# A change to a kernel

A Trainium2 kernel in Tile. Each change is traced through the code before it is run; then its result is given, and at the end why.

## The inputs

The reference program's inputs, by name, type and shape:

~~~text
L0_attn_X: float32 [2, 2048, 512]
L0_attn_ln_g: float32 [512]
L0_attn_ln_b: float32 [512]
L0_attn_Wq: float32 [512, 512]
L0_attn_bq: float32 [512]
L0_attn_Wk: float32 [512, 512]
L0_attn_bk: float32 [512]
L0_attn_Wv: float32 [512, 512]
L0_attn_bv: float32 [512]
L0_attn_Wo: float32 [512, 512]
L0_attn_bo: float32 [512]
L0_ffn_gate_up_packed: int32 [2816, 64]
L0_ffn_gate_up_scales: float16 [4, 2816]
L0_ffn_down_packed: int32 [512, 176]
L0_ffn_down_scales: float16 [11, 512]
~~~

## The kernel

This version passes the check below. Parts that the changes do not touch are left out, as marked.

~~~python
import math
from contextlib import ExitStack
from itertools import accumulate
import concourse.bass as bass
import concourse.tile as tile
from concourse import mybir
from concourse.masks import make_identity
from concourse._compat import with_exitstack
F32 = mybir.dt.float32
F32R = mybir.dt.float32r
F16 = mybir.dt.float16
BF16 = mybir.dt.bfloat16
FP8 = mybir.dt.float8e4
I32 = mybir.dt.int32
AF = mybir.ActivationFunctionType
ALU = mybir.AluOpType
AX = mybir.AxisListType
PSUM = bass.MemoryType.PSUM
DRAM = bass.MemoryType.DRAM
P = 128
D = 512
TB = 512
NB, S = 2, 2048
NT = NB * S
NBLK = NT // TB
NH, DH = 16, 32
NHG = 4
I = 1408
NIT = I // P
NOT = 2 * NIT
NG = D // P
LN_EPS = 1e-5
RMS_EPS = 1e-6
NEG = -1e30
NJ = S // TB
FIRST_A = 5
@with_exitstack
def macaron(ctx, tc, x, ln_g, ln_b, Wq, bq, Wk, bk, Wv, bv, Wo, bo,
# ... lines 39 to 41 left out
    outf = out.rearrange("b s d -> (b s) d")
    const = ctx.enter_context(tc.tile_pool(name="const", bufs=1))
    dram = ctx.enter_context(tc.tile_pool(name="dram", bufs=1, space=DRAM))
    sb = ctx.enter_context(tc.tile_pool(name="sb", bufs=1))
    x1_d = dram.tile([NT, D], F32, name="x1_d")
    wd_d = dram.tile([(NIT + 1) // 2, P, 4, D], F32, name="wd_d")
    q_d = dram.tile([NB, NH, 96, S], F32, name="q_d")
    k_d = dram.tile([NB, NH, 98, S], F32, name="k_d")
    v_d = dram.tile([NT, D], F32, name="v_d")
    rec_d = dram.tile([NB * NHG * NJ, 4, TB], F32, name="rec_d")
    av_d = dram.tile([2, D, NT], F32, name="av_d")
    SLOTS = dict(kt=6, u=10, ea=2, eh=3, ex=2)
    def quad(tag, name, dt=F32R):
        return sb.tile([P, 4, TB], dt, name=name, tag=tag, bufs=SLOTS[tag])
    def duo(tag, name, dt=F32):
        return sb.tile([P, 2, TB], dt, name=name, tag=tag, bufs=SLOTS[tag])
    def small(shape, name, dt=F32, bufs=4):
        return sb.tile(shape, dt, name=name, tag=name, bufs=bufs)
    def scratch(name):
        return sb.tile([P, 2, P], F32, name=name, tag="scratch", bufs=1)
    def row(src):
        t = sb.tile([P, D], F32, name="row", tag="row", bufs=1)
        nc.sync.dma_start(out=t, in_=src.rearrange("(o d) -> o d", o=1).broadcast_to([P, D]))
        return t
    ident = const.tile([P, P], F32, name="ident")
    make_identity(nc, ident)
    ident_b = const.tile([P, P], BF16, name="ident_b")
    make_identity(nc, ident_b)
    ones32 = const.tile([P, DH], F32, name="ones32")
    nc.vector.memset(ones32, 1.0)
    mhalf = const.tile([P, 1], F32, name="mhalf")
    nc.vector.memset(mhalf, -0.5)
    mask_qk = const.tile([P, TB], BF16, name="mask_qk")
# ... lines 75 to 77 left out
    mask_kq = const.tile([P, P], BF16, name="mask_kq")
    nc.vector.memset(mask_kq, 0.0)
    nc.gpsimd.affine_select(out=mask_kq, in_=mask_kq, pattern=[[1, P]], base=0,
                            channel_multiplier=-1, compare_op=ALU.is_ge, fill=NEG)
    v_gu = const.tile([P, NG, 2 * I], F32R, name="v_gu")
    s_gu = const.tile([P, NOT, NG], F32, name="s_gu")
    s_dn = const.tile([P, 4, NIT], F32, name="s_dn")
    prev = {}
    nosync = mybir.DependencyInfo(mybir.DependencyClass.NoSync, mybir.DependencyReason.DATA)
    def pin(eng, bi):
        if eng in prev:
            tc.add_manual_dep(bi.ins, prev[eng].name, nosync, reason="order")
        prev[eng] = bi.ins
    def mm(ps, lhsT, rhs, start, stop):
        pin('pe', nc.tensor.matmul(out=ps, lhsT=lhsT, rhs=rhs, start=start, stop=stop))
    def tr(ps, src, idn):
        pin('pe', nc.tensor.transpose(ps, src, idn))
    def load(out, in_):
        bi = nc.sync.dma_start(out=out, in_=in_)
        if 'pe' in prev:
            tc.add_manual_dep(bi.ins, prev['pe'].name, nosync, reason="slot")
    def run_all(gen):
        for _ in gen:
            pass
    def unpack(w4, t1, t2, by):
        shl, shr, band, bor = (ALU.logical_shift_left, ALU.logical_shift_right,
                               ALU.bitwise_and, ALU.bitwise_or)
        _, t, g, _ = w4.shape
# ... lines 106 to 117 left out
    def dequant(pp, wd, ready, after_first):
        W = sb.tile([P, 2048], I32, name="W", tag="u", bufs=SLOTS["u"])
        Wd = sb.tile([P, 2048], I32, name="Wd", tag="u", bufs=SLOTS["u"])
        tmp = sb.tile([P, 2048], I32, name="tmp", tag="u", bufs=SLOTS["u"])
        hf = sb.tile([P, 4096], F16, name="hf", tag="u", bufs=SLOTS["u"])
        sc = sb.tile([P, 4096], F16, name="sc", tag="u", bufs=SLOTS["u"])[:NG, :2 * I]
        scp = sb.tile([P, 4096], F16, name="scp", tag="u", bufs=SLOTS["u"])[:NG, :2 * I]
# ... lines 125 to 131 left out
        def load_w(a, b):
            for part in range(2):
                for h in range(2):
                    o = part * NIT
                    nc.sync.dma_start(out=w[64 * h:64 * h + 64, o + a:o + b],
                                      in_=src[h][:, o + a:o + b])
# ... lines 138 to 147 left out
        pss = pp.tile([P, 1024], F16, name="pss", tag="mm")
# ... lines 149 to 151 left out
        for c, its in enumerate(chunks):
# ... lines 153 to 158 left out
            if c == 0:
                yield
                psd = pp.tile([P, 1024], F16, name="psd", tag="mm")
# ... lines 162 to 170 left out
            for k, it in enumerate(its):
                for part in range(2):
                    pt = pp.tile([P, 4, P], F32, name="pt", tag="mm")
# ... lines 174 to 178 left out
                pt = pp.tile([P, 4, P], F32, name="pt", tag="mm")
# ... lines 180 to 193 left out
    def ln_scale(xs, double):
        st = small([P, 6], "st")
        nc.vector.bn_stats(st, xs)
        mv = small([P, 2], "mv")
        nc.vector.bn_aggr(mv, st)
        var = mv[:, 1:2]
        ve = small([P, 1], "ve")
        nc.vector.tensor_scalar(ve, var, LN_EPS, None, ALU.add)
        r1 = small([P, 1], "r1")
        nc.gpsimd.tensor_tensor(r1, ve, mhalf, ALU.pow)
        if not double:
            return mv, r1
        v2 = small([P, 1], "v2")
        nc.vector.tensor_tensor(v2, r1, r1, ALU.mult)
        nc.vector.tensor_scalar(v2, v2, var, LN_EPS, ALU.mult, ALU.add)
        r2 = small([P, 1], "r2")
        nc.gpsimd.tensor_tensor(r2, v2, mhalf, ALU.pow)
        nc.vector.tensor_tensor(r2, r2, r1, ALU.mult)
        return mv, r2
    def prep(ps, xs, res, tag="u", affine=None, before=None, last=False):
        hi, lo = quad(tag, "xhi"), quad(tag, "xlo")
        res += [hi, lo]
        xns = []
        def norm(s):
            x_ = xs(s)
            mv, r = ln_scale(x_, affine is not None)
            if affine is not None:
                xn = dst = srcv = x_
            else:
                if s % 2 == 0:
                    xns.append(duo("ex", "xn"))
                xn = xns[s // 2][:, s % 2, :]
                dst = xn.rearrange("p (g h b) -> p g h b", g=NG, h=2)
                srcv = x_.rearrange("p (g b h) -> p g h b", g=NG, h=2)
            nc.vector.tensor_scalar(dst, srcv, mv[:, 0:1], r, ALU.subtract, ALU.mult)
            return xn
        def trans(s, xn):
            c = slice(s * P, (s + 1) * P)
            pt = ps()
            pt = pt.rearrange("p (g t) -> p g t", t=P)
            for g in range(NG):
                tr(pt[:, g, :], xn[:, g * P:(g + 1) * P], ident)
                if g < NG - 1:
                    yield
            src = pt
            if affine is not None:
                gT, bT = affine
                src = xn.rearrange("p (g t) -> p g t", t=P)
                for g in range(NG):
                    nc.vector.tensor_scalar(src[:, g, :], pt[:, g, :], gT[:, g:g + 1],
                                            bT[:, g:g + 1], ALU.mult, ALU.add)
            nc.scalar.activation(hi[:, :, c], src, AF.Copy)
            eng = nc.vector if affine is None else nc.gpsimd
            eng.tensor_tensor(lo[:, :, c], src, hi[:, :, c].bitcast(F32), ALU.subtract)
            yield
        ready = []
        for s in range(4):
            if before is not None:
                yield from before(s)
            ready.append((s, norm(s)))
            yield
            if not last and s >= 2:
                yield from trans(*ready.pop(0))
        for r in ready:
            yield from trans(*r)
    def filler(gen, total, slots, start=0):
        state = [gen, -start, 0]
        def step(all_=False):
            state[1] += 1
            while state[0] is not None and (all_ or state[2] * (slots - start) < total * state[1]):
                state[2] += 1
                try:
                    next(state[0])
                except StopIteration:
                    state[0] = None
        return step
    def blk(t, b, s):
        return t[b * TB + s * P:b * TB + (s + 1) * P, :]
    def load_x(src, b):
        xt = quad("u", "xt", F32)
        for s in range(4):
            load(xt[:, s, :], blk(src, b, s))
        return xt
    LAG = 2
    AFTER = 12
    X_AT = 32
    X7_AT = 24
    QS = 8
    QS0 = 4
    EW = nc.gpsimd
    EV = nc.vector
    WSLOT = 84, 60
    X0_AT = 28
    DN_SPLIT = (2, 1, 2, 1, 2, 1, 2, 1)
    def ffn_stream(pp, pd, wd, blocks, first, dst, fill, weights=None, after=None):
        pend = []
        def down(b, it, hp, xt, dn):
            wh, wl = (wd[it // 2][:, 2 * (it % 2) + i, :] for i in range(2))
            for s in range(4):
                c = slice(s * P, (s + 1) * P)
                if it == 0:
                    dn.append(pd.tile([P, D], F32, name=f"dn{s}", tag=f"dn{s}"))
                mm(dn[s], hp[:, 0, c], wh, it == 0, False)
                yield
                mm(dn[s], hp[:, 0, c], wl, False, False)
                yield
                mm(dn[s], hp[:, 1, c], wh, False, it == NIT - 1)
                if it == NIT - 1:
                    ss = small([P, 1], "ss")
                    sq = scratch("sq").rearrange("p a b -> p (a b)").bitcast(BF16)
                    nc.scalar.activation(sq, dn[s], AF.Square, accum_out=ss)
                    nc.vector.tensor_scalar(ss, ss, 4.0 / D, 4.0 * RMS_EPS, ALU.mult, ALU.add)
                    rr = small([P, 1], "rr")
                    nc.gpsimd.tensor_tensor(rr, ss, mhalf, ALU.pow)
                    nc.vector.scalar_tensor_tensor(xt[:, s, :], in0=dn[s], scalar=rr,
                                                   in1=xt[:, s, :], op0=ALU.mult, op1=ALU.add)
                    nc.sync.dma_start(out=blk(dst, b, s), in_=xt[:, s, :])
                yield
        def advance(n):
            for _ in range(n):
                if next(pend[0], 1) == 1:
                    pend.pop(0)
                    return
        cur = first
        for b in blocks:
            xt, hi, lo = cur
            step, nxt = fill(b)
            dn = []
            for it in range(NIT):
                a = duo("ea", "a")
                drain = len(pend) >= LAG
                for part in range(2):
                    ot = it + part * NIT
                    acc = a[:, part, :]
                    for g in range(NG):
                        if weights and b == blocks[0]:
                            weights(it, 4 * part + g)
                        pg = pp.tile([P, TB], F32, name="pg", tag="mm")
                        w = v_gu[:, g, ot * P:(ot + 1) * P]
                        mm(pg, w, hi[:, g, :], True, False)
                        mm(pg, w, lo[:, g, :], False, True)
                        sg = s_gu[:, ot, g:g + 1]
                        if g == 0:
                            nc.scalar.activation(acc, pg, AF.Copy, scale=sg)
                        else:
                            nc.vector.scalar_tensor_tensor(acc, in0=pg, scalar=sg, in1=acc,
                                                           op0=ALU.mult, op1=ALU.add)
                        if drain:
                            advance(DN_SPLIT[4 * part + g])
                        step()
                    if part == 0:
                        nc.scalar.activation(acc, acc, AF.Silu)
                if drain:
                    assert next(pend[0], 1) == 1
                    pend.pop(0)
                h = a[:, 1, :]
                nc.gpsimd.tensor_tensor(h, a[:, 0, :], h, ALU.mult)
                hp = duo("eh", "hp", F32R)
                nc.scalar.activation(hp[:, 0, :], h, AF.Copy)
                nc.gpsimd.tensor_tensor(hp[:, 1, :], h, hp[:, 0, :].bitcast(F32), ALU.subtract)
                pend.append(down(b, it, hp, xt, dn))
            step(True)
            cur = nxt
        for g in pend:
            run_all(g)
            if after:
                for _ in range(AFTER):
                    next(after(cur))
        return cur
    gT, bT, bqT, bkT = (const.tile([P, NG], F32, name=n) for n in ("gT", "bT", "bqT", "bkT"))
    wd = [quad("kt", f"wd{i}") for i in range((NIT + 1) // 2)]
    ws = []
    def load_weight(W, eng, res, tag="u", raw_tag="u"):
        raw = quad(raw_tag, "raw", F32)
        load(raw, W.rearrange("(g p) d -> p g d", p=P))
        yield
        hi, lo = quad(tag, "whi"), quad(tag, "wlo")
        res.append((hi, lo))
        for g in range(NG):
            nc.scalar.activation(hi[:, g], raw[:, g], AF.Copy)
            eng.tensor_tensor(lo[:, g], raw[:, g], hi[:, g].bitcast(F32), ALU.subtract)
            yield
    def normed_x1(b):
        x_ = []
        for s in range(4):
            if s % 2 == 0:
                x_.append(duo("ex", "x1"))
            load(x_[-1][:, s % 2, :], blk(x1_d, b, s))
        return lambda s: x_[s // 2][:, s % 2, :]
    def qkv(b, hi, lo, new):
        bb, t0 = b // NJ, (b % NJ) * TB
        def three(ps, L, R):
            k = 0
            for x_, y_ in ((0, 0), (0, 1), (1, 0)):
                for g in range(NG):
                    mm(ps, L[x_](g), R[y_](g), k == 0, k == 3 * NG - 1)
                    k += 1
                    yield
        for w, bias in enumerate((bqT, bkT)):
            for f in range(4):
                ps = new()
                yield from three(ps, [lambda g, W=W: W[:, g, f * P:(f + 1) * P] for W in ws[w]],
                                 [lambda g, X=X: X[:, g, :] for X in (hi, lo)])
                q2 = duo("eh", "q2", F32R)
                qh, ql = q2[:, 0, :], q2[:, 1, :]
                nc.scalar.activation(qh, ps, AF.Identity, bias=bias[:, f:f + 1])
                nc.vector.scalar_tensor_tensor(ql, in0=ps, scalar=bias[:, f:f + 1],
                                               in1=qh.bitcast(F32), op0=ALU.add,
                                               op1=ALU.subtract)
                dst = (q_d, k_d)[w][bb, 4 * f:4 * f + 4, :, t0:t0 + TB]
                for src, r in ((qh, 0), (ql, 1), (qh, 2)) if w == 0 else \
                        ((qh, 0), (qh, 1), (ql, 2)):
                    nc.sync.dma_start(out=dst[:, 32 * r:32 * r + 32, :], in_=src.bitcast(F32))
        for s in range(4):
            ps = new()
            yield from three(ps, [lambda g, X=X: X[:, g, s * P:(s + 1) * P] for X in (hi, lo)],
                             [lambda g, W=W: W[:, g, :] for W in ws[2]])
            if s % 2 == 0:
                vt = duo("ea", "vt")
            nc.vector.tensor_tensor(vt[:, s % 2, :], ps, bvb, ALU.add)
            nc.sync.dma_start(out=blk(v_d, b, s), in_=vt[:, s % 2, :])
    blk0, x1_1, wv = [], [], []
    with tc.tile_pool(name="pp1", bufs=4, space=PSUM) as pp, \
            tc.tile_pool(name="pd1", bufs=1, space=PSUM) as pd:
        def ps1():
            return pp.tile([P, TB], F32, name="ps", tag="mm")
        def normed_x(b, nxt):
            if not nxt:
                nxt.append(load_x(xf, b))
            yield
            yield from prep(ps1, lambda s: nxt[0][:, s, :], nxt)
        def first_x1(x_, nxt):
            yield
            yield from prep(ps1, x_, nxt, affine=(gT, bT))
            x1_1.append(normed_x1(1))
            wv.append(load_weight(Wv, EV, ws, "u", "kt"))
            next(wv[0])
            yield
        def both(*fs):
            def step(all_=False):
                for f in fs:
                    f(all_)
            return step
        def fill1(b):
            nxt = []
            if b == 4:
                ones = duo("ea", "ones")
                nc.gpsimd.memset(ones, 1.0)
                for c in range(4):
                    nc.sync.dma_start(
                        out=k_d[:, :, 96:98, c * TB:(c + 1) * TB].rearrange("b h r t -> (b h) r t"),
                        in_=ones[:NB * NH])
            if 0 < b < NBLK - 1:
                nxt.append(load_x(xf, b + 1))
            step = filler(normed_x(b + 1, nxt), 21, 84, X_AT if b else X0_AT) \
                if b < NBLK - 1 else filler(first_x1(normed_x1(0), nxt), 22, 84, X7_AT)
            if b < NBLK - 2:
                return step, nxt
            w = filler(load_weight(Wq if b == NBLK - 2 else Wk, EW, ws), 5, *WSLOT)
            return both(w, step), nxt
        first = []
        ready = [0]
        dq = dequant(pp, wd, ready, lambda: first.append(load_x(xf, 0)))
        next(dq)
        for t, src in ((gT, ln_g), (bT, ln_b), (bqT, bq), (bkT, bk)):
            nc.sync.dma_start(out=t, in_=src.rearrange("(g p) -> p g", p=P))
        bvb = row(bv)
        run_all(prep(ps1, lambda s: first[0][:, s, :], first))
        def weights(it, slot):
            while ready[0] <= it:
                next(dq)
            if slot % 2 and ready[0] < min(it + 3, NIT):
                next(dq)
        def after1(halves):
            if not blk0:
                blk0.append(qkv(0, *halves, ps1))
                run_all(wv[0])
            return blk0[0]
        first = ffn_stream(pp, pd, wd, range(NBLK), first, x1_d, fill1, weights, after1)
        run_all(dq)
    scale = 1.0 / math.sqrt(DH)
    steps = [(b, hg, j) for b in range(NB) for hg in range(NHG) for j in range(NJ)]
    EARLY = 2
    ktiles, vtiles, qtiles = {}, {}, {}
    def load_qk(i):
        b, hg, j = steps[i]
        for tiles, src, tag in ((ktiles, k_d, "kt"), (qtiles, q_d, "kt" if i < EARLY else "u")):
            n = src.shape[2]
            t = quad(tag, "k" if src is k_d else "q")[:98]
            load(t[:n].bitcast(F32), src[b, 4 * hg:4 * hg + 4, :, j * TB:(j + 1) * TB]
                 .rearrange("h r t -> r h t"))
            tiles[steps[i]] = t
    def load_v(b, hg, i):
        t = sb.tile([P, 8, P], F32, name="v", tag="eh", bufs=SLOTS["eh"])
        load(t, v_d[b * S + i * 8 * P:b * S + (i + 1) * 8 * P, hg * P:(hg + 1) * P]
             .rearrange("(k p) d -> p k d", p=P))
        vtiles[b, hg, i] = t
    at = dict(pe=0.0, dve=0.0, act=0.0, pool=0.0)
    free = dict(pa=[0.0] * 3, st=[0.0] * 3)
    mode = [0]
    def spend(eng, cost, ready=0.0):
        at[eng] = max(at[eng], ready) + cost
        return at[eng]
    def pe_spend(cost, ready=0.0, tiled=False):
        if mode[0] and not tiled:
            cost += 87
        mode[0] = tiled
        return spend('pe', cost, ready)
    def ring(name, t):
        free[name] = free[name][1:] + [t]
    SUMS = {4: "0ppp", 8: "0ppdpppp", 12: "0ppdppddpppp", 16: "0ppdppddppdppppe"}
    LASTSUM = "0ddpddpddpddpddp"
    PRO_AT = 14
    DEN_LAG = 3
    MARGIN = 0.13
    AHEAD = 2
    RAMP = 0.2
    SLACK = 0.03
    def a_cost(w):
        return 65 + w * 1.04
    def st_cost(k, n):
        return 4 * max(min(TB, P * (n - k)), 256) / 2.4
    def pv_cost(k, n):
        return 87 + min(TB, P * (n - k)) / 0.6 * (1 + (SUMS[n][k] == 'd' and k > 0 and SUMS[n][k - 1] != 'd'))
    def share(costs):
        t = list(accumulate(costs, initial=0))
        return [x / t[-1] for x in t], t[-1]
    fa, ta = share(sum(4 * a_cost(P * (qs + 1)) + 4 * j * a_cost(TB) for qs in range(4))
                   for j in range(NJ))
    fb, tb = share(sum(st_cost(k, n) + pv_cost(k, n) for k in range(n))
                   for n in range(4, 4 * NJ + 4, 4))
    lead = max(fa[j + 1] - fb[j] for j in range(NJ)) + MARGIN
    def target(x):
        if x >= fb[NJ - 1]:
            return x + lead
        j = max(j for j in range(NJ - 1) if fb[j] <= x)
        y = [fa[j + 1] + RAMP, fa[j + 2] + RAMP]
        return min(y[0] + (y[1] - y[0]) * (x - fb[j]) / (fb[j + 1] - fb[j]), x + lead)
    psums = ctx.enter_context(ExitStack())
    psA = psums.enter_context(tc.tile_pool(name="psA", bufs=3, space=PSUM))
    def pass_a():
        todo = []
        cost = 0
        for i, (b, hg, j) in enumerate(steps):
            if EARLY < i + 1 < len(steps):
                load_qk(i + 1)
            qt = qtiles[b, hg, j]
            mx = small([P, 16, NJ], "mx", bufs=2)
            for h in range(4):
                for qs in range(4):
                    lq = qt[0:96, h, qs * P:(qs + 1) * P]
                    for c in range(j + 1):
                        w = TB if c < j else (qs + 1) * P
                        m = max(w, 256)
                        yield cost, free['pa'][0]
                        cost = a_cost(w)
                        pa = psA.tile([P, TB], F32, name="pa", tag="pa")
                        mm(pa[:, :m], lq, ktiles[b, hg, c][0:96, h, :m], True, True)
                        t = pe_spend(m / 2.4 + 3, free['pa'][0])
                        ring('pa', spend('dve', cost, t + 200) + 60)
                        mo = mx[:, 4 * h + qs, c:c + 1]
                        if c < j:
                            pin('dve', nc.vector.tensor_reduce(mo, pa, AX.X, ALU.max))
                        else:
                            pin('dve', nc.vector.tensor_tensor_reduce(
                                out=pa[:, :w], in0=pa[:, :w], in1=mask_qk[:, TB - w:],
                                scale=1.0, scalar=2 * NEG, op0=ALU.add, op1=ALU.max,
                                accum_out=mo))
                        if todo and next(todo[0], 1) == 1:
                            todo.pop(0)
            todo.append(put_max(qt, mx, j + 1))
        for g in todo:
            run_all(g)
    def put_max(qt, mx, nch):
        yield
        m = mx[:, :, 0]
        if nch > 1:
            m = small([P, 16], "m", bufs=2)
            pin('dve', nc.vector.tensor_reduce(m, mx[:, :, :nch], AX.X, ALU.max))
        for _ in range(4):
            yield
        pm = psA.tile([P, TB], F32, name="pm", tag="pa")
        tr(pm[0:16, 0:P], m, ident)
        ring('pa', pe_spend(110, free['pa'][0]) + 420)
        t = scratch("mm")[0:16].bitcast(F32R)
        ml, mh = t[:, 0, :], t[:, 1, :]
        mf = ml.bitcast(F32)
        pin('act', nc.scalar.activation(mf, pm[0:16, 0:P], AF.Copy, scale=-1.0))
        pin('act', nc.scalar.activation(mh, mf, AF.Copy))
        spend('act', 320, at['pe'] + 200)
        yield
        yield
        pin('dve', nc.vector.tensor_tensor(ml, mf, mh.bitcast(F32), ALU.subtract))
        spend('dve', 150)
        for r, t in ((96, mh), (97, ml)):
            nc.sync.dma_start(out=qt[r:r + 1].bitcast(F32)
                              .rearrange("o h (s q) -> o (h s) q", q=P),
                              in_=t.bitcast(F32))
    with tc.tile_pool(name="pp2", bufs=5, space=PSUM) as pp:
        def ps2():
            return pp.tile([P, TB], F32, name="ps", tag="mm")
        ga, ra = pass_a(), None
        cur = first
        slot = [0]
        pa_ = 0.0
        EARLY_N = sum(16 * (j + 1) for j in range(EARLY))
        na = 0
        def ahead(b):
            nonlocal ra, pa_, na
            if b >= FIRST_A:
                slot[0] += 1
                if na < EARLY_N and na * (NBLK - FIRST_A) * 144 < slot[0] * (EARLY_N + 1):
                    ra = next(ga)
                    pa_ += ra[0]
                    na += 1
        LOADS = (FIRST_A - 1, 40), (FIRST_A, 40), (NBLK - 1, 20)
        for b in range(NBLK):
            nxt = []
            step = lambda all_=False: None
            if b + 1 < NBLK:
                x_ = normed_x1(b + 1) if b else x1_1[0]
                step = filler(prep(ps2, x_, nxt, affine=(gT, bT)), 20, 134 if b else 144 - 4 * AFTER, QS if b else QS0)
            n = 0
            for _ in qkv(b, *cur, ps2) if b else blk0[0]:
                step()
                ahead(b)
                n += 1
                if (b, n) in LOADS:
                    load_qk(LOADS.index((b, n)))
            step(True)
            cur = nxt
    psB = psums.enter_context(tc.tile_pool(name="psB", bufs=3, space=PSUM))
    psC = psums.enter_context(tc.tile_pool(name="psC", bufs=1, space=PSUM))
    for e in at:
        at[e] = 0.0
    for r in free:
        free[r] = [0.0] * 3
    def den_mm(den, src, c, start, stop):
        for h in range(4):
            mm(den[h * 32:(h + 1) * 32, c:], ones32, src[:, h, c:], start, stop)
        pe_spend((TB - c) / 0.6 + 60, 0, True)
    def who(s, k):
        return LASTSUM[k] if s == steps[-1] else SUMS[4 * s[2] + 4][k]
    pos = [0]
    def pass_b():
        units = [(s, k) for s in steps for k in range(4 * (s[2] + 1))]
        state, done = {}, {}
        def scores(s, k, h):
            b, hg, j = s
            r = k - 4 * j
            q0 = P * max(r, 0)
            c0 = min(q0, TB - 256)
            m = 1 if c0 < 256 else 2
            if h % m:
                return
            kt, qt = ktiles[b, hg, k // 4], qtiles[s]
            if h == 0:
                state[s, k] = quad("u", "p", F32), q0
            p = state[s, k][0]
            st = psB.tile([P, TB], F32, name="st", tag="st")
            st = st[:, c0:].rearrange("p (o q) -> p o q", o=1) if m == 1 else \
                st.rearrange("p (o q) -> p o q", o=2)
            for i in range(m):
                mm(st[:, i, :], kt[:, h + i, (k % 4) * P:(k % 4 + 1) * P], qt[:, h + i, c0:],
                   i == 0, r < 0)
                t = pe_spend((TB - c0) / 2.4 + 3, free['st'][0])
            if r >= 0:
                mask = mask_kq.rearrange("p (o q) -> p o q", o=1).broadcast_to([P, m, P])
                mm(st[:, :, q0 - c0:q0 - c0 + P], ident_b, mask, False, True)
                t = pe_spend(107)
            t = spend('act', m * (TB - q0) * 0.833 + 52, t + 200)
            ring('st', t + 60)
            done[s, k] = t
            pin('act', nc.scalar.activation(p[:, h:h + m, q0:], st[:, :, q0 - c0:], AF.Exp,
                                            scale=scale))
        def finish(s, out, den, acc):
# ... lines 670 to 672 left out
            if new:
                den = psC.tile([P, TB], F32, name="den", tag="den")
# ... lines 675 to 705 left out
        for i, (s, k) in enumerate(units):
            pos[0] = i
            b, hg, j = s
            n = 4 * (j + 1)
            cost = pv_cost(k, n)
            nxt = units[i + AHEAD] if i + AHEAD < len(units) else None
            if nxt:
                cost += st_cost(nxt[1], 4 * nxt[0][2] + 4)
            for h in range(2):
                yield cost / 4, free['st'][0]
                if nxt:
                    scores(*nxt, h)
            if i == 0 or (j == NJ - 1 and k == 8 and i + 8 < len(units)):
                nb, nhg, _ = units[min(i, 1) * (i + 8)][0]
                load_v(nb, nhg, 0)
                load_v(nb, nhg, 1)
            if k == 0:
                av = psC.tile([P, TB], F32, name="av", tag="av")
                den, acc = None, None
            p, q0 = state.pop((s, k))
            ready = done.pop((s, k)) + 60
            yield 0, ready
            v = vtiles[b, hg, k // 8]
            for h in range(4):
                mm(av[h * 32:(h + 1) * 32, q0:], v[:, k % 8, h * 32:(h + 1) * 32],
                   p[:, h, q0:], k == 0, k == n - 1)
            pe_spend((TB - q0) / 0.6 + 60, ready, True)
            if k == 1 and late:
                next(late[-1])
# ... lines 735 to 742 left out
            elif how != "p":
                if group is None:
                    group = p, q0
                else:
                    g = group[0]
                    spend('dve', 60 + 4.17 * (TB - q0), at['pe'])
                    pin('dve', nc.vector.tensor_tensor(g[:, :, q0:], g[:, :, q0:], p[:, :, q0:],
                                                       ALU.add))
                if how == "e" or after != "d":
                    new = den is None
                    if new:
                        den = psC.tile([P, TB], F32, name="den", tag="den")
                    direct.append((i + (1 if group[0] is p or s == steps[-1] else DEN_LAG), den, *group, new, False))
                    group = None
            if k == n - 1:
                out_av = duo(("ea", "ex")[j % 2], "out_av", F32R)
                pin('act', nc.scalar.activation(out_av[:, 0, :].bitcast(F32), av, AF.Copy))
                spend('act', 478, at['pe'] + 200)
            for h in range(2, 4):
                yield cost / 4, free['st'][0]
                if nxt:
                    scores(*nxt, h)
            if how == "p":
                spend('pool', 105 + 8.5 * (TB - q0), at['pe'])
                pin('pool', nc.gpsimd.tensor_tensor(acc[:, :, q0:], acc[:, :, q0:],
                                                    p[:, :, q0:], ALU.add))
            if k == n - 1:
                late.append(finish(s, out_av, den, acc))
        while direct:
            den_mm(*direct.pop(0)[1:])
        for g in late:
            run_all(g)
    def load4(b):
        xt = quad("u", "xt", F32)
        for s in range(4):
            load(xt[:, s, :], blk(x1_d, b, s))
        at_ = [quad("u", "at") for _ in range(2)]
        for i in range(2):
            load(at_[i].bitcast(F32), av_d[i, :, b * TB:(b + 1) * TB]
                 .rearrange("(g p) t -> p g t", p=P))
        return xt, at_
    def prep4(b, ps_, eng, last=False):
        xt, at_ = load4(b)
        def oproj(s):
            eng.tensor_tensor(xt[:, s, :], xt[:, s, :], bob, ALU.add)
            ps = ps_()
            k = 0
            for a, w in ((0, 0), (0, 1), (1, 0)):
                for g in range(NG):
                    mm(ps, at_[a][:, g, s * P:(s + 1) * P], wo[w][:, g, :], k == 0, k == 11)
                    k += 1
                    if k < 12:
                        yield
            nc.vector.tensor_tensor(xt[:, s, :], xt[:, s, :], ps, ALU.add)
            yield
        nxt = [xt]
        return prep(ps_, lambda s: xt[:, s, :], nxt, tag="u", before=oproj, last=last), nxt
    def load_wd(i, tag):
        wd[i] = quad(tag, f"wd{i}")
        n = min(4, 2 * (NIT - 2 * i))
        load(wd[i][:, :n].bitcast(F32), wd_d[i, :, :n])
    gb = pass_b()
    ra, rb = next(ga), next(gb)
    pb_ = 0.0
    pro, done = None, 0
    while ra or rb:
        if not ra and pro is None:
            bob = row(bo)
            wo = []
            run_all(load_weight(Wo, nc.vector, wo, "kt", "u"))
            wo = wo[0]
            pro, first = prep4(0, lambda: psA.tile([P, TB], F32, name="ps", tag="pa"),
                               nc.vector, True)
            wd = [None] * ((NIT + 1) // 2)
            for i in range(1, 5):
                load_wd(i, "kt")
        if not (ra and rb):
            go_a = bool(ra)
        else:
            gap = pa_ / ta - target(pb_ / tb)
            ea, eb = max(ra[1], at['pe']), max(rb[1], at['pe'])
            if gap < -SLACK or gap > SLACK or abs(ea - eb) < 1:
                go_a = gap < 0
            else:
                go_a = ea < eb
        if go_a:
            ra = next(ga, None)
            pa_ += ra[0] if ra else 0
        else:
            rb = next(gb, None)
            pb_ += rb[0] if rb else 0
            if pro is not None and done < 51 and pos[0] >= len(steps) * (2 * NJ + 2) - PRO_AT:
                next(pro)
                done += 1
    for i in (0, 5):
        load_wd(i, "u")
    run_all(pro)
    psums.close()
    with tc.tile_pool(name="pp4", bufs=4, space=PSUM) as pp, \
            tc.tile_pool(name="pd4", bufs=1, space=PSUM) as pd:
        def fill4(b):
            if b + 1 < NBLK:
                g, nxt = prep4(b + 1, lambda: pp.tile([P, TB], F32, name="ps", tag="mm"),
                               nc.gpsimd)
                return filler(g, 68, 84, 24), nxt
            return (lambda all_=False: None), None
        ffn_stream(pp, pd, wd, range(NBLK), first, outf, fill4)
_INS = ['L0_attn_X', 'L0_attn_ln_g', 'L0_attn_ln_b', 'L0_attn_Wq', 'L0_attn_bq', 'L0_attn_Wk',
        'L0_attn_bk', 'L0_attn_Wv', 'L0_attn_bv', 'L0_attn_Wo', 'L0_attn_bo',
        'L0_ffn_gate_up_packed', 'L0_ffn_gate_up_scales', 'L0_ffn_down_packed',
        'L0_ffn_down_scales']
_OUTS = [((2, 2048, 512), 'float32')]
def kernel(**inputs):
# ... lines 856 to 859 left out
    from concourse.bass_utils import run_bass_kernel_spmd as _run
    nc = _bacc.Bacc("TRN2", target_bir_lowering=False, num_devices=1)
    arrays, args = {}, []
    for name in _INS:
        a = _np.ascontiguousarray(inputs[name])
        arrays[f"in_{name}_dram"] = a
        args.append(nc.dram_tensor(f"in_{name}_dram", a.shape, _mybir.dt.from_np(a.dtype), kind="ExternalInput").ap())
    for i, (shape, dtype) in enumerate(_OUTS):
        dt = _mybir.dt.from_np(_np.dtype(dtype))
        args.append(nc.dram_tensor(f"out_{i}_dram", shape, dt, kind="ExternalOutput").ap())
# ... lines 870 to 875 left out
~~~

## The check

Each version is built for the chip and then run in the instruction-level simulator with its race detector on. The run must end, and the outputs must be finite and agree with the reference within bounds. A version can fail by a data race, a semaphore race, a deadlock, NaN or inf, wrong values, a read of memory that it has not written, or a refusal by the build. The simulator fills memory that was never written with NaN and refuses most reads of bytes that still belong to an earlier tile. Tile gives a tile its slot at its first write; tiles of one tag take their slots in the order in which the code first writes them, while other ready work may be reordered; a deadlock over slots is found when the kernel is built.

## Change 1, to the kernel above

~~~diff
--- before.py
+++ after.py
@@ -92,10 +92,11 @@
         pin('pe', nc.tensor.matmul(out=ps, lhsT=lhsT, rhs=rhs, start=start, stop=stop))
     def tr(ps, src, idn):
         pin('pe', nc.tensor.transpose(ps, src, idn))
-    def load(out, in_):
-        bi = nc.sync.dma_start(out=out, in_=in_)
+    def after_pe(bi):
         if 'pe' in prev:
             tc.add_manual_dep(bi.ins, prev['pe'].name, nosync, reason="slot")
+    def load(out, in_):
+        after_pe(nc.sync.dma_start(out=out, in_=in_))
     def run_all(gen):
         for _ in gen:
             pass
@@ -211,9 +212,7 @@
         nc.vector.tensor_tensor(r2, r2, r1, ALU.mult)
         return mv, r2
     def prep(ps, xs, res, tag="u", affine=None, before=None, last=False):
-        hi, lo = quad(tag, "xhi"), quad(tag, "xlo")
-        res += [hi, lo]
-        xns = []
+        xns, halves = [], []
         def norm(s):
             x_ = xs(s)
             mv, r = ln_scale(x_, affine is not None)
@@ -228,6 +227,10 @@
             nc.vector.tensor_scalar(dst, srcv, mv[:, 0:1], r, ALU.subtract, ALU.mult)
             return xn
         def trans(s, xn):
+            if s == 0:
+                halves.extend(quad(tag, name) for name in ("xhi", "xlo"))
+                res.extend(halves)
+            hi, lo = halves
             c = slice(s * P, (s + 1) * P)
             pt = ps()
             pt = pt.rearrange("p (g t) -> p g t", t=P)
@@ -285,14 +288,14 @@
     WSLOT = 84, 60
     X0_AT = 28
     DN_SPLIT = (2, 1, 2, 1, 2, 1, 2, 1)
-    def ffn_stream(pp, pd, wd, blocks, first, dst, fill, weights=None, after=None):
+    def ffn_stream(new, wd, blocks, first, dst, fill, weights=None):
         pend = []
         def down(b, it, hp, xt, dn):
             wh, wl = (wd[it // 2][:, 2 * (it % 2) + i, :] for i in range(2))
             for s in range(4):
                 c = slice(s * P, (s + 1) * P)
                 if it == 0:
-                    dn.append(pd.tile([P, D], F32, name=f"dn{s}", tag=f"dn{s}"))
+                    dn.append(new(f"dn{s}"))
                 mm(dn[s], hp[:, 0, c], wh, it == 0, False)
                 yield
                 mm(dn[s], hp[:, 0, c], wl, False, False)
@@ -328,7 +331,7 @@
                     for g in range(NG):
                         if weights and b == blocks[0]:
                             weights(it, 4 * part + g)
-                        pg = pp.tile([P, TB], F32, name="pg", tag="mm")
+                        pg = new("mm")
                         w = v_gu[:, g, ot * P:(ot + 1) * P]
                         mm(pg, w, hi[:, g, :], True, False)
                         mm(pg, w, lo[:, g, :], False, True)
@@ -341,6 +344,7 @@
                         if drain:
                             advance(DN_SPLIT[4 * part + g])
                         step()
+                        yield False
                     if part == 0:
                         nc.scalar.activation(acc, acc, AF.Silu)
                 if drain:
@@ -356,10 +360,7 @@
             cur = nxt
         for g in pend:
             run_all(g)
-            if after:
-                for _ in range(AFTER):
-                    next(after(cur))
-        return cur
+            yield True
     gT, bT, bqT, bkT = (const.tile([P, NG], F32, name=n) for n in ("gT", "bT", "bqT", "bkT"))
     wd = [quad("kt", f"wd{i}") for i in range((NIT + 1) // 2)]
     ws = []
@@ -412,7 +413,7 @@
                 vt = duo("ea", "vt")
             nc.vector.tensor_tensor(vt[:, s % 2, :], ps, bvb, ALU.add)
             nc.sync.dma_start(out=blk(v_d, b, s), in_=vt[:, s % 2, :])
-    blk0, x1_1, wv = [], [], []
+    x1_1, wv, cur = [], [], []
     with tc.tile_pool(name="pp1", bufs=4, space=PSUM) as pp, \
             tc.tile_pool(name="pd1", bufs=1, space=PSUM) as pd:
         def ps1():
@@ -436,17 +437,17 @@
             return step
         def fill1(b):
             nxt = []
-            if b == 4:
-                ones = duo("ea", "ones")
+            if b == 1:
+                ones = quad("u", "ones", F32)[:NB * NH, :2]
                 nc.gpsimd.memset(ones, 1.0)
                 for c in range(4):
                     nc.sync.dma_start(
                         out=k_d[:, :, 96:98, c * TB:(c + 1) * TB].rearrange("b h r t -> (b h) r t"),
-                        in_=ones[:NB * NH])
+                        in_=ones)
             if 0 < b < NBLK - 1:
                 nxt.append(load_x(xf, b + 1))
             step = filler(normed_x(b + 1, nxt), 21, 84, X_AT if b else X0_AT) \
-                if b < NBLK - 1 else filler(first_x1(normed_x1(0), nxt), 22, 84, X7_AT)
+                if b < NBLK - 1 else filler(first_x1(normed_x1(0), cur), 22, 84, X7_AT)
             if b < NBLK - 2:
                 return step, nxt
             w = filler(load_weight(Wq if b == NBLK - 2 else Wk, EW, ws), 5, *WSLOT)
@@ -464,13 +465,16 @@
                 next(dq)
             if slot % 2 and ready[0] < min(it + 3, NIT):
                 next(dq)
-        def after1(halves):
-            if not blk0:
-                blk0.append(qkv(0, *halves, ps1))
-                run_all(wv[0])
-            return blk0[0]
-        first = ffn_stream(pp, pd, wd, range(NBLK), first, x1_d, fill1, weights, after1)
-        run_all(dq)
+        def new1(tag):
+            return (pp if tag == "mm" else pd).tile([P, TB], F32, name="pg" if tag == "mm" else tag, tag=tag)
+        blk0 = None
+        for tail in ffn_stream(new1, wd, range(NBLK), first, x1_d, fill1, weights):
+            if tail:
+                if blk0 is None:
+                    run_all(wv[0])
+                    blk0 = qkv(0, *cur, ps1)
+                for _ in range(AFTER):
+                    next(blk0)
     scale = 1.0 / math.sqrt(DH)
     steps = [(b, hg, j) for b in range(NB) for hg in range(NHG) for j in range(NJ)]
     EARLY = 2
@@ -491,6 +495,7 @@
     at = dict(pe=0.0, dve=0.0, act=0.0, pool=0.0)
     free = dict(pa=[0.0] * 3, st=[0.0] * 3)
     mode = [0]
+    pos_a = [0]
     def spend(eng, cost, ready=0.0):
         at[eng] = max(at[eng], ready) + cost
         return at[eng]
@@ -503,7 +508,8 @@
         free[name] = free[name][1:] + [t]
     SUMS = {4: "0ppp", 8: "0ppdpppp", 12: "0ppdppddpppp", 16: "0ppdppddppdppppe"}
     LASTSUM = "0ddpddpddpddpddp"
-    PRO_AT = 14
+    PRO_AT = 17
+    P4_WAIT = 14
     DEN_LAG = 3
     MARGIN = 0.13
     AHEAD = 2
@@ -535,6 +541,7 @@
         todo = []
         cost = 0
         for i, (b, hg, j) in enumerate(steps):
+            pos_a[0] = i
             if EARLY < i + 1 < len(steps):
                 load_qk(i + 1)
             qt = qtiles[b, hg, j]
@@ -563,7 +570,8 @@
                             todo.pop(0)
             todo.append(put_max(qt, mx, j + 1))
         for g in todo:
-            run_all(g)
+            for _ in g:
+                yield 0, at['dve']
     def put_max(qt, mx, nch):
         yield
         m = mx[:, :, 0]
@@ -593,7 +601,6 @@
         def ps2():
             return pp.tile([P, TB], F32, name="ps", tag="mm")
         ga, ra = pass_a(), None
-        cur = first
         slot = [0]
         pa_ = 0.0
         EARLY_N = sum(16 * (j + 1) for j in range(EARLY))
@@ -614,12 +621,16 @@
                 x_ = normed_x1(b + 1) if b else x1_1[0]
                 step = filler(prep(ps2, x_, nxt, affine=(gT, bT)), 20, 134 if b else 144 - 4 * AFTER, QS if b else QS0)
             n = 0
-            for _ in qkv(b, *cur, ps2) if b else blk0[0]:
+            for _ in qkv(b, *cur, ps2) if b else blk0:
                 step()
                 ahead(b)
                 n += 1
                 if (b, n) in LOADS:
                     load_qk(LOADS.index((b, n)))
+                if (b, n) == (NBLK - 1, 104):
+                    after_pe(nc.scalar.activation(small([P, 1], "e0", bufs=1), mhalf, AF.Exp))
+                    load_v(0, 0, 0)
+                    load_v(0, 0, 1)
             step(True)
             cur = nxt
     psB = psums.enter_context(tc.tile_pool(name="psB", bufs=3, space=PSUM))
@@ -715,8 +726,8 @@
                 yield cost / 4, free['st'][0]
                 if nxt:
                     scores(*nxt, h)
-            if i == 0 or (j == NJ - 1 and k == 8 and i + 8 < len(units)):
-                nb, nhg, _ = units[min(i, 1) * (i + 8)][0]
+            if j == NJ - 1 and k == 8 and i + 8 < len(units):
+                nb, nhg, _ = units[i + 8][0]
                 load_v(nb, nhg, 0)
                 load_v(nb, nhg, 1)
             if k == 0:
@@ -755,7 +766,7 @@
                     direct.append((i + (1 if group[0] is p or s == steps[-1] else DEN_LAG), den, *group, new, False))
                     group = None
             if k == n - 1:
-                out_av = duo(("ea", "ex")[j % 2], "out_av", F32R)
+                out_av = duo("eh" if s == steps[-1] else ("ea", "ex")[j % 2], "out_av", F32R)
                 pin('act', nc.scalar.activation(out_av[:, 0, :].bitcast(F32), av, AF.Copy))
                 spend('act', 478, at['pe'] + 200)
             for h in range(2, 4):
@@ -801,21 +812,38 @@
         wd[i] = quad(tag, f"wd{i}")
         n = min(4, 2 * (NIT - 2 * i))
         load(wd[i][:, :n].bitcast(F32), wd_d[i, :, :n])
+    pools = []
+    def new4(tag):
+        if not pools:
+            return psA.tile([P, TB], F32, name="pg", tag="pa")
+        return pools[tag != "mm"].tile([P, TB], F32, name="pg" if tag == "mm" else tag, tag=tag)
+    def fill4(b):
+        if b + 1 < NBLK:
+            g, nxt = prep4(b + 1, lambda: new4("mm"), nc.gpsimd)
+            return filler(g, 68, 84, 24), nxt
+        return (lambda all_=False: None), None
     gb = pass_b()
     ra, rb = next(ga), next(gb)
     pb_ = 0.0
-    pro, done = None, 0
+    pro, done, early, stream = None, 0, 0, None
+    PRO_N = 1
+    EARLY4 = 8
+    wait, wo, wd, wds = P4_WAIT, None, [None] * ((NIT + 1) // 2), [None]
     while ra or rb:
-        if not ra and pro is None:
+        if pos_a[0] == len(steps) - 1 and not wo:
             bob = row(bo)
-            wo = []
-            run_all(load_weight(Wo, nc.vector, wo, "kt", "u"))
-            wo = wo[0]
-            pro, first = prep4(0, lambda: psA.tile([P, TB], F32, name="ps", tag="pa"),
-                               nc.vector, True)
-            wd = [None] * ((NIT + 1) // 2)
-            for i in range(1, 5):
-                load_wd(i, "kt")
+            wo = [quad("kt", "wo") for _ in range(2)]
+            for c in range(2):
+                raw = duo("eh", "raw")
+                load(raw, Wo[c * D // 2:(c + 1) * D // 2].rearrange("(g p) d -> p g d", p=P))
+                for g in range(2):
+                    hi, lo = (w[:, 2 * c + g] for w in wo)
+                    nc.scalar.activation(hi, raw[:, g], AF.Copy)
+                    nc.vector.tensor_tensor(lo, raw[:, g], hi.bitcast(F32), ALU.subtract)
+        if not ra and wait:
+            wait -= 1
+        elif not ra and pro is None and not stream:
+            pro, first = prep4(0, lambda: new4("mm"), nc.vector, True)
         if not (ra and rb):
             go_a = bool(ra)
         else:
@@ -830,23 +858,32 @@
             pa_ += ra[0] if ra else 0
         else:
             rb = next(gb, None)
+            if pos[0] == len(steps) * (2 * NJ + 2) - 16 + 4 * len(wds):
+                wds.append(load_wd(len(wds), "kt"))
             pb_ += rb[0] if rb else 0
-            if pro is not None and done < 51 and pos[0] >= len(steps) * (2 * NJ + 2) - PRO_AT:
-                next(pro)
-                done += 1
+            if pro and pos[0] >= len(steps) * (2 * NJ + 2) - PRO_AT:
+                done += PRO_N
+                while pro and done >= 1:
+                    if next(pro, 1) == 1:
+                        pro, stream = None, ffn_stream(new4, wd, range(NBLK), first, outf, fill4)
+                    done -= 1
+            elif stream and early < EARLY4:
+                next(stream)
+                early += 1
+    if pro:
+        run_all(pro)
+        stream = ffn_stream(new4, wd, range(NBLK), first, outf, fill4)
+    load_wd(4, "kt")
     for i in (0, 5):
         load_wd(i, "u")
-    run_all(pro)
+    while early < EARLY4:
+        next(stream)
+        early += 1
     psums.close()
     with tc.tile_pool(name="pp4", bufs=4, space=PSUM) as pp, \
             tc.tile_pool(name="pd4", bufs=1, space=PSUM) as pd:
-        def fill4(b):
-            if b + 1 < NBLK:
-                g, nxt = prep4(b + 1, lambda: pp.tile([P, TB], F32, name="ps", tag="mm"),
-                               nc.gpsimd)
-                return filler(g, 68, 84, 24), nxt
-            return (lambda all_=False: None), None
-        ffn_stream(pp, pd, wd, range(NBLK), first, outf, fill4)
+        pools += [pp, pd]
+        run_all(stream)
 _INS = ['L0_attn_X', 'L0_attn_ln_g', 'L0_attn_ln_b', 'L0_attn_Wq', 'L0_attn_bq', 'L0_attn_Wk',
         'L0_attn_bk', 'L0_attn_Wv', 'L0_attn_bv', 'L0_attn_Wo', 'L0_attn_bo',
         'L0_ffn_gate_up_packed', 'L0_ffn_gate_up_scales', 'L0_ffn_down_packed',
~~~

### Trace

1. Hunks in order.
- `after_pe` is split out of `load`.
- `prep` calls `quad(tag, "xhi")`/`"xlo"` in `trans` at `s == 0`; tags "u".
- `ffn_stream` becomes a generator. PSUM tiles come from `new(tag)`; it yields False per gate matmul pair and True per tail `down`.
- `cur` is now an outer list, and `first_x1` fills it.
- `ones` moves to b == 1, tag "u", `[:NB * NH, :2]`.
- `run_all(dq)` goes; `new1` and the tail loop are added.
- `pos_a` is added; `PRO_AT` becomes 17; `P4_WAIT` is 14.
- `pass_a` yields inside its last `put_max`.
- `e0` (ACT Exp) is added, and the first `load_v` pair (tag "eh") moves, into `qkv` of block 7 at n = 104.
- The last `out_av` uses "eh".
- Wo goes through two "eh" raws into "kt", at `pos_a` 31. `load_wd` 1..3 is spread over pass B, and phase 4 starts inside pass B through `new4` on psA.

2. Do the late `quad` calls change what callers unpack? `trans` runs first with s = 0, since `ready.pop(0)` starts there, so `halves` is filled once. For block 0 `first` becomes [xt, hi, lo]; `nxt` does the same. `step(True)` exhausts the filler before `cur = nxt`, hence `xt, hi, lo = cur` finds three entries. A slot is given at first write, which was already in `trans`, so the slot order does not move.

3. Is the outer `cur` filled before `qkv(0, *cur, ps1)`? fill1(7) passes the outer list to `first_x1`; `step(True)` ends block 7 before the tail, giving [hi, lo]. The tail holds two pending `down` generators (LAG 2), so 24 steps of `blk0` run, matching `144 - 4 * AFTER` loosely as a pacing number only. `run_all(wv[0])` comes before the generator's first `next`, so `ws[2]` exists when read.

4. Removed `run_all(dq)`: what might it have executed? `weights` drives `dq` until `ready[0]` is NIT = 11. Whether code follows the last yield is in left-out lines of `dequant`. The printed lines do not decide it; it remains a residual risk.

5. `ones`: a [32, 2, 512] slice is memset, and exactly that is sent to 32 x 2 x 512 of `k_d` rows 96:98, so no unwritten byte is read. At b = 1 tag "u" holds at most xt0, xt1, hi1, lo1, ones, xt2, hi2, lo2: eight of ten.

6. `load_v` at (7, 104): Q and K take 96 yields, and the last `q2` is emitted on the resume that leads to n = 97. All "eh" `q2` tiles therefore precede the v tiles. Rows 0..2047 of `v_d` come from blocks 0..3, already written, and block 7 writes other rows. `e0` reads `mhalf`, which is memset, and is never read itself. ACT reads and writes SBUF here, which is legal.

7. Space, in bytes per partition. kt 49152, u 81920, ea/eh/ex 28672, `v_gu` 45056: 204800. `s_gu` 352 and `s_dn` 192: 205344. Ident and masks 2208 with `mhalf`: 207552. Four vectors 128, row 2048, scratch 1024, eight smalls 1024, mx 512, m 128: 212416. With 32 for `e0`: 212448, against about 212992 (208 KiB, as the Trainium skill's SBUF page gives it). Left-out lines may allocate more; the growth is one 32-byte pad.

8. Can pass B read rows 96 and 97 of the last q before `put_max` emits their write, now that `pass_a` yields there? Costs give fa about 0, .077, .269, .577, 1 and fb about 0, .072, .262, .572, 1, so lead is about .56. Pass A ends near 8.0 while B is near 7.44. Once B passes about 7.47 the gap is below -SLACK, and `yield 0` leaves `pa_` unchanged, so A is chosen until its seven or so yields are gone. Scores of step 31 start at unit 302, near 7.56. The `go_a = gap < 0` line keeps the order.

9. Wo at `pos_a` 31: A at 7.577, B near 7.02, so head group 2 of batch 1 is essentially emitted. "kt" holds k26..k31; wo needs k26 and k27, which no later score reads. "eh" holds both v tiles of the last group plus one slot for raw0; raw1 takes raw0's slot after its reads, then `out_av`. Even if B lags slightly, nothing in the pinned PE chain needs wo yet. Each raw is [128, 2, 512], and `2 * c + g` covers 0..3. `bob` reuses the bufs=1 row after `bvb`'s last reader.

10. `load_wd`: units number 320. The test fires at 308, 312, 316; 320 is never reached, so wd1, wd2, wd3 load, then 4 explicitly, then 0 and 5. With AHEAD 2, k28 is last used at unit 305, k29 at 309, k30 at 313, and k31 at 317, each before the load that wants its slot. `down` first reads wd after the eight early steps, so no entry is None.

11. Does "u" deadlock with `pro` inside pass B? `prep4(0)` comes around unit 303; `pro` has 4 x 13 + 4 x 4 = 68 yields, at five per unit. All 48 oproj matmuls are emitted by yield 52, so `at_` is released before hi and lo are written near unit 313. Tag "u" then has q31, xt, hi, lo and six slots for p. Peak need is acc, a group, and p(i)..p(i+2): five.

12. The stream then starts near 316 and claims xt1 and two `at`. Live: q31, xt0, hi0, lo0, acc, p12, p13, p14 and perhaps the group at 10. The group goes with `den_mm` in unit 316 and p12 after its Pool add, so the three fit. p15 must wait for p14's DVE add, which needs PV(14). PE reaches PV(14) after scores(15), whose two st tiles plus p14's second fill psB's three. No PE instruction before PV(14) needs p15, so the cycle does not close. Starting one unit earlier gives the same answer with p14 waiting on p12. `finish` is partly left out and could hold "u" tiles.

13. PSUM in the early stream: eight `pg` tiles on psA's three slots, each drained by ACT or DVE into `a` ("ea"). fill4(0)'s filler has start 24, so no prep tile appears in the eight steps, and no `dn` is requested before `pools` is set. After `psums.close()` new tiles come from pp4/pd4, eight banks. `hp` is first written in step nine.

14. Phase 4 "u": xt0, hi0, lo0, xt1, two at1, wd0, wd5, hi1, lo1 is exactly ten; later blocks repeat it once xt0 goes.

15. Weighing: no printed line produces a failure. The riskiest new access is the stream's "u" loads ahead of the last p tiles, closed by `AHEAD = 2` and psB's three buffers. The unseen end of `dequant` and the nearly full SBUF remain. A pass is expected; a slot deadlock would be the likeliest failure.

Verdict before the run: it passes the check (chance of passing: 81 in 100).

### Result

The version passed the check.

## Why change 1 passed

A near version deadlocked:

~~~text
DeadlockException: Deadlock detected!
Tile wd4_19190 (needed by I-19191, InstDMACopy from kernel.py::96) is waiting for a slot of tag 'kt' of pool 'sb' (bufs=6); all of that tag's slots are held by k_18073, wd1_19184, wd2_19186, wd3_19188, wo_18479, wo_18480.
Tile p_19609 (needed by I-19613, InstActivation from kernel.py::673) is waiting for a slot of tag 'u' of pool 'sb' (bufs=10); all of that tag's slots are held by at_19592, at_19593, p_19171, p_19500, p_19563, q_18075, xhi_19496, xlo_19497, xt_19175, xt_19587.
[cut]
~~~

From that version to this one (the hunks that bear on the fault; 4 others are left out):

~~~diff
--- before.py
+++ after.py
@@ -508,6 +509,6 @@
     SUMS = {4: "0ppp", 8: "0ppdpppp", 12: "0ppdppddpppp", 16: "0ppdppddppdppppe"}
     LASTSUM = "0ddpddpddpddpddp"
-    PRO_AT = 16
-    P4_WAIT = 20
+    PRO_AT = 17
+    P4_WAIT = 14
     DEN_LAG = 3
     MARGIN = 0.13
@@ -822,7 +827,7 @@
     pb_ = 0.0
     pro, done, early, stream = None, 0, 0, None
-    PRO_N = 1.3
-    EARLY4 = 16
-    wait, wo = P4_WAIT, None
+    PRO_N = 1
+    EARLY4 = 8
+    wait, wo, wd, wds = P4_WAIT, None, [None] * ((NIT + 1) // 2), [None]
     while ra or rb:
         if pos_a[0] == len(steps) - 1 and not wo:
@@ -840,7 +845,4 @@
         elif not ra and pro is None and not stream:
             pro, first = prep4(0, lambda: new4("mm"), nc.vector, True)
-            wd = [None] * ((NIT + 1) // 2)
-            for i in range(1, 5):
-                load_wd(i, "kt")
         if not (ra and rb):
             go_a = bool(ra)
@@ -870,4 +874,5 @@
         run_all(pro)
         stream = ffn_stream(new4, wd, range(NBLK), first, outf, fill4)
+    load_wd(4, "kt")
     for i in (0, 5):
         load_wd(i, "u")
~~~

The weak spot is tag `u` late in pass B. Once the stream starts, q31, xt, hi, lo, acc, the next xt and two `at` hold eight of ten slots, leaving two for `p`.

The near version's `PRO_N = 1.3` ends the 68-yield prologue early: counting from `PRO_AT = 16`, the stream's first call falls in the last yield of unit 314. Its message fits: those eight plus `p_19500` and `p_19563`, likely k=10's (the group, held for a `den_mm` in unit 316) and k=12's, with `p_19609` likely k=13's.

k=13 has c0 = 128, so m = 1: four `st` tiles on `psB`'s three buffers. No Exp can drain them without the `p` slot, and the pinned PE order puts PV(12) and that `den_mm` behind the fourth tile. The cycle closes. `wd4_19190` waits for `k_18073`, which the blocked scores still read: likely a consequence, though `load_wd(4, "kt")` was also moved after the loop.

With `PRO_N = 1` and `PRO_AT = 17` the stream starts about the end of unit 316. Then only k=15's tile can be short, and its c0 = 256 gives m = 2: two `st` tiles, so PE reaches PV(14).

The rule, a tile needing a slot that only later pinned work can free, comes from the code's order and the message. A build-time deadlock reaches no chip.

The trace in hindsight. Step 12, with step 11's 68 yields at five per unit, decided it: a start near unit 316 and only two `st` tiles for k=15. No step's conclusion is false, but step 12 words one reason wrongly: p14's DVE add reads only p14 and the group and does not need PV(14); it is the release of p14's slot that needs both. Its side claim about starting one unit earlier survives a recount (not run), since k=14 also has m = 2; two units earlier is the near version's case, which was not examined. Step 15 credits `AHEAD = 2` and the three buffers; the late start is the missing part of that reason. Steps 4 and 12 leaned on left-out lines of `dequant` and `finish`, step 7 on possible left-out allocations. The pass settles those three doubts for the check.

To carry over. When a later phase is started inside a loop still claiming slots of the same tag, count the slots left at its first call, then check whether the next tile's pinned matmuls fit their PSUM ring before the work that frees a slot. Repeat for starts a few units earlier, because a pacing constant alone may hold the margin.
